# First attention layer: per-head mean subtraction of q and k moved from each tile into the projection weights and biases

A Trainium2 kernel in raw Bass, reviewed for correctness before it was run.

## The reference

~~~python
import numpy as np
import jax
import jax.numpy as jnp
def _softmax(x, axis=-1):
    return jax.nn.softmax(x, axis=axis)
def _gelu(x):
    return jax.nn.gelu(x, approximate=True)
def _silu(x):
    return jax.nn.silu(x)
def _sigmoid(x):
    return jax.nn.sigmoid(x)
def _layernorm(x, axis=-1, eps=1e-05):
    m = jnp.mean(x, axis=axis, keepdims=True)
    v = jnp.var(x, axis=axis, keepdims=True)
    return (x - m) / jnp.sqrt(v + eps)
def _scatter_add(tgt, idx, src, axis=0):
    return tgt.at[idx].add(src)
def _segment_sum(src, seg, n):
    return jax.ops.segment_sum(src, seg, n)
kernel_name = 'mk_xattn_ffn_d2_seqx_r8_58e187'
def setup_inputs(seed: int=0):
    np.random.seed(seed)
    _w = jnp.asarray
    def _rec_inputs():
        import jax
        import jax.numpy as jnp
        _rk = jax.random.key(seed)
        x = 7.22e-05 + 1 * jax.random.normal(jax.random.fold_in(_rk, 1), (32, 64, 256), jnp.float32)
        _lenS = 64 - jax.random.randint(jax.random.fold_in(_rk, 7), (32,), 0, max(1, 64 // 4) + 1, jnp.int32)
        _lenS2 = 64 - jax.random.randint(jax.random.fold_in(_rk, 8), (32,), 0, max(1, 64 // 4) + 1, jnp.int32)
        _ctx_1024P = jax.random.normal(jax.random.fold_in(_rk, 11), (32, 16, 128), jnp.float32)
        _ctx_1024c = jax.random.dirichlet(jax.random.fold_in(_rk, 511), 0.3 * jnp.ones((16,), jnp.float32), (32, 64))
        _ctx_1024t = jnp.einsum('bsk,bkd->bsd', _ctx_1024c, _ctx_1024P)
        _ctx_1024t = _ctx_1024t * jax.lax.rsqrt(jnp.mean(jnp.square(_ctx_1024t)) + 1e-12) * 0.953939
        ctx_1024 = -0.000673644 + 1.00013 * (_ctx_1024t + 0.3 * jax.random.normal(jax.random.fold_in(_rk, 611), (32, 64, 128), jnp.float32))
        return (x, ctx_1024)
    x, ctx_1024 = _rec_inputs()
    def _L0_xattn_setup():
        import jax, jax.numpy as jnp
        import numpy as np
        B, S1, S2, DCA = (2, 256, 128, 16)
        QDIM, KDIM, H = (256, 128, 16)
        HD = QDIM // H
        SCALE = HD ** (-0.5)
        EPS = 1e-06
        DCA_WEIGHT = 1.0
        def _ln(t, w, b):
            m = jnp.mean(t, axis=-1, keepdims=True)
            v = jnp.var(t, axis=-1, keepdims=True)
            return (t - m) * jax.lax.rsqrt(v + EPS) * w + b
        def _attn(q, k, v):
            s = jnp.einsum('bhqd,bhkd->bhqk', q, k) * SCALE
            p = jax.nn.softmax(s, axis=-1)
            return jnp.einsum('bhqk,bhkd->bhqd', p, v)
        key = jax.random.key(seed)
        ks = jax.random.split(key, 8)
        w = lambda k, shape: jax.random.normal(k, shape, jnp.float32) * 0.02
        return {'x': jax.random.normal(ks[0], (B, S1, QDIM), jnp.float32), 'y': jax.random.normal(ks[1], (B, S2 + DCA, KDIM), jnp.float32), 'Wq': w(ks[2], (QDIM, QDIM)), 'bq': jnp.zeros((QDIM,), jnp.float32), 'Wk': w(ks[3], (KDIM, QDIM)), 'bk': jnp.zeros((QDIM,), jnp.float32), 'Wv': w(ks[4], (KDIM, QDIM)), 'bv': jnp.zeros((QDIM,), jnp.float32), 'Wkv_dca': w(ks[5], (KDIM, 2 * QDIM)), 'bkv_dca': jnp.zeros((2 * QDIM,), jnp.float32), 'qn_w': jnp.ones((HD,), jnp.float32), 'qn_b': jnp.zeros((HD,), jnp.float32), 'kn_w': jnp.ones((HD,), jnp.float32), 'kn_b': jnp.zeros((HD,), jnp.float32), 'kn_dca_w': jnp.ones((HD,), jnp.float32), 'kn_dca_b': jnp.zeros((HD,), jnp.float32), 'Wo': w(ks[6], (QDIM, QDIM)), 'bo': jnp.zeros((QDIM,), jnp.float32)}
    _L0_xattn_all = _L0_xattn_setup()
    _L0_xattn_in = {k: v for k, v in _L0_xattn_all.items() if k in ('Wq', 'bq', 'Wk', 'bk', 'Wv', 'bv', 'Wkv_dca', 'bkv_dca', 'qn_w', 'qn_b', 'kn_w', 'kn_b', 'kn_dca_w', 'kn_dca_b', 'Wo', 'bo')}
    del _L0_xattn_all
    def _L0_ffn_setup():
        import jax, jax.numpy as jnp
        import numpy as np
        B, S, H, I = (1, 64, 256, 768)
        def _quantized_matmul(x, w, scale):
            wq = w.astype(jnp.float8_e4m3fn).astype(x.dtype)
            y = jnp.einsum('bsi,io->bso', x, wq)
            return y * scale
        key = jax.random.key(seed)
        ks = jax.random.split(key, 7)
        return {'x': jax.random.normal(ks[0], (B, S, H), dtype=jnp.float32), 'gate_w': jax.random.normal(ks[1], (H, I), dtype=jnp.float32) * 0.02, 'up_w': jax.random.normal(ks[2], (H, I), dtype=jnp.float32) * 0.02, 'down_w': jax.random.normal(ks[3], (I, H), dtype=jnp.float32) * 0.02, 'gate_scale': jax.random.uniform(ks[4], (I,), dtype=jnp.float32, minval=0.5, maxval=1.5), 'up_scale': jax.random.uniform(ks[5], (I,), dtype=jnp.float32, minval=0.5, maxval=1.5), 'down_scale': jax.random.uniform(ks[6], (H,), dtype=jnp.float32, minval=0.5, maxval=1.5)}
    _L0_ffn_all = _L0_ffn_setup()
    _L0_ffn_in = {k: v for k, v in _L0_ffn_all.items() if k in ('gate_w', 'up_w', 'down_w', 'gate_scale', 'up_scale', 'down_scale')}
    del _L0_ffn_all
    def _L1_xattn_setup():
        import jax, jax.numpy as jnp
        import numpy as np
        EPS = 1e-05
        def rmsnorm(x, g, eps=EPS):
            var = jnp.mean(jnp.square(x), axis=-1, keepdims=True)
            return x * jax.lax.rsqrt(var + eps) * g
        key = jax.random.key(seed)
        ks = jax.random.split(key, 8)
        B, Sq, Skv = (2, 512, 64)
        dim, cdim, H, D = (256, 128, 16, 128)
        inner = H * D
        s = lambda f: 1.0 / np.sqrt(f)
        return {'hidden_states': jax.random.normal(ks[0], (B, Sq, dim), jnp.float32), 'encoder_hidden_states': jax.random.normal(ks[1], (B, Skv, cdim), jnp.float32), 'Wq': jax.random.normal(ks[2], (dim, inner), jnp.float32) * s(dim), 'Wk': jax.random.normal(ks[3], (cdim, inner), jnp.float32) * s(cdim), 'Wv': jax.random.normal(ks[4], (cdim, inner), jnp.float32) * s(cdim), 'Wo': jax.random.normal(ks[5], (inner, dim), jnp.float32) * s(inner), 'gq': jnp.ones((D,), jnp.float32), 'gk': jnp.ones((D,), jnp.float32)}
    _L1_xattn_all = _L1_xattn_setup()
    _L1_xattn_in = {k: v for k, v in _L1_xattn_all.items() if k in ('Wq', 'Wk', 'Wv', 'Wo', 'gq', 'gk')}
    del _L1_xattn_all
    def _L1_ffn_setup():
        import jax, jax.numpy as jnp
        import numpy as np
        BF16 = jnp.bfloat16
        E4M3 = jnp.float8_e4m3fn
        FEATURES = 256
        HIDDEN = 1024
        B, S = (4, 256)
        def _qdot(x, w, out_dtype=BF16):
            return jnp.dot(x.astype(E4M3), w.astype(E4M3), preferred_element_type=out_dtype)
        key = jax.random.key(seed)
        k1, k2, k3 = jax.random.split(key, 3)
        x = jax.random.normal(k1, (B, S, FEATURES), dtype=BF16)
        w_gating = jax.random.normal(k2, (2, FEATURES, HIDDEN), dtype=jnp.float32) / np.sqrt(FEATURES)
        w_linear = jax.random.normal(k3, (HIDDEN, FEATURES), dtype=jnp.float32) / np.sqrt(HIDDEN)
        return {'x': x, 'w_gating': w_gating, 'w_linear': w_linear}
    _L1_ffn_all = _L1_ffn_setup()
    _L1_ffn_in = {k: v for k, v in _L1_ffn_all.items() if k in ('w_gating', 'w_linear')}
    del _L1_ffn_all
    return {'x': x, 'ctx_1024': ctx_1024, 'L0_xattn_Wq': _L0_xattn_in['Wq'], 'L0_xattn_bq': _L0_xattn_in['bq'], 'L0_xattn_Wk': _L0_xattn_in['Wk'], 'L0_xattn_bk': _L0_xattn_in['bk'], 'L0_xattn_Wv': _L0_xattn_in['Wv'], 'L0_xattn_bv': _L0_xattn_in['bv'], 'L0_xattn_Wkv_dca': _L0_xattn_in['Wkv_dca'], 'L0_xattn_bkv_dca': _L0_xattn_in['bkv_dca'], 'L0_xattn_qn_w': _L0_xattn_in['qn_w'], 'L0_xattn_qn_b': _L0_xattn_in['qn_b'], 'L0_xattn_kn_w': _L0_xattn_in['kn_w'], 'L0_xattn_kn_b': _L0_xattn_in['kn_b'], 'L0_xattn_kn_dca_w': _L0_xattn_in['kn_dca_w'], 'L0_xattn_kn_dca_b': _L0_xattn_in['kn_dca_b'], 'L0_xattn_Wo': _L0_xattn_in['Wo'], 'L0_xattn_bo': _L0_xattn_in['bo'], 'L0_ffn_gate_w': _L0_ffn_in['gate_w'], 'L0_ffn_up_w': _L0_ffn_in['up_w'], 'L0_ffn_down_w': _L0_ffn_in['down_w'], 'L0_ffn_gate_scale': _L0_ffn_in['gate_scale'], 'L0_ffn_up_scale': _L0_ffn_in['up_scale'], 'L0_ffn_down_scale': _L0_ffn_in['down_scale'], 'L1_xattn_Wq': _L1_xattn_in['Wq'], 'L1_xattn_Wk': _L1_xattn_in['Wk'], 'L1_xattn_Wv': _L1_xattn_in['Wv'], 'L1_xattn_Wo': _L1_xattn_in['Wo'], 'L1_xattn_gq': _L1_xattn_in['gq'], 'L1_xattn_gk': _L1_xattn_in['gk'], 'L1_ffn_w_gating': _L1_ffn_in['w_gating'], 'L1_ffn_w_linear': _L1_ffn_in['w_linear']}
def reference(x, ctx_1024, L0_xattn_Wq, L0_xattn_bq, L0_xattn_Wk, L0_xattn_bk, L0_xattn_Wv, L0_xattn_bv, L0_xattn_Wkv_dca, L0_xattn_bkv_dca, L0_xattn_qn_w, L0_xattn_qn_b, L0_xattn_kn_w, L0_xattn_kn_b, L0_xattn_kn_dca_w, L0_xattn_kn_dca_b, L0_xattn_Wo, L0_xattn_bo, L0_ffn_gate_w, L0_ffn_up_w, L0_ffn_down_w, L0_ffn_gate_scale, L0_ffn_up_scale, L0_ffn_down_scale, L1_xattn_Wq, L1_xattn_Wk, L1_xattn_Wv, L1_xattn_Wo, L1_xattn_gq, L1_xattn_gk, L1_ffn_w_gating, L1_ffn_w_linear):
    import jax
    import jax.numpy as jnp
    def _L0_xattn_ref(x, y, Wq, bq, Wk, bk, Wv, bv, Wkv_dca, bkv_dca, qn_w, qn_b, kn_w, kn_b, kn_dca_w, kn_dca_b, Wo, bo):
        import jax, jax.numpy as jnp
        import numpy as np
        B, S1, S2, DCA = (2, 256, 128, 16)
        QDIM, KDIM, H = (256, 128, 16)
        HD = QDIM // H
        SCALE = HD ** (-0.5)
        EPS = 1e-06
        DCA_WEIGHT = 1.0
        def _ln(t, w, b):
            m = jnp.mean(t, axis=-1, keepdims=True)
            v = jnp.var(t, axis=-1, keepdims=True)
            return (t - m) * jax.lax.rsqrt(v + EPS) * w + b
        def _attn(q, k, v):
            s = jnp.einsum('bhqd,bhkd->bhqk', q, k) * SCALE
            p = jax.nn.softmax(s, axis=-1)
            return jnp.einsum('bhqk,bhkd->bhqd', p, v)
        b, s1, _ = x.shape
        y_dca = y[:, -DCA:, :]
        y_main = y[:, :-DCA, :]
        kv_dca = (y_dca @ Wkv_dca + bkv_dca).reshape(b, DCA, 2, H, HD)
        k_dca = _ln(kv_dca[:, :, 0], kn_dca_w, kn_dca_b)
        v_dca = kv_dca[:, :, 1]
        s2 = y_main.shape[1]
        q = _ln((x @ Wq + bq).reshape(b, s1, H, HD), qn_w, qn_b)
        kv = jnp.concatenate([y_main @ Wk + bk, y_main @ Wv + bv], axis=-1)
        kv = kv.reshape(b, s2, H, 2 * HD)
        k = _ln(kv[..., :HD], kn_w, kn_b)
        v = kv[..., HD:]
        qT = q.transpose(0, 2, 1, 3)
        ctx = _attn(qT, k.transpose(0, 2, 1, 3), v.transpose(0, 2, 1, 3))
        ctx = ctx.transpose(0, 2, 1, 3).reshape(b, s1, QDIM)
        ctx_dca = _attn(qT, k_dca.transpose(0, 2, 1, 3), v_dca.transpose(0, 2, 1, 3))
        ctx_dca = ctx_dca.transpose(0, 2, 1, 3).reshape(b, s1, QDIM)
        ctx = ctx + DCA_WEIGHT * ctx_dca
        return ctx @ Wo + bo
    def _L0_ffn_ref(x, gate_w, up_w, down_w, gate_scale, up_scale, down_scale):
        import jax, jax.numpy as jnp
        import numpy as np
        B, S, H, I = (1, 64, 256, 768)
        def _quantized_matmul(x, w, scale):
            wq = w.astype(jnp.float8_e4m3fn).astype(x.dtype)
            y = jnp.einsum('bsi,io->bso', x, wq)
            return y * scale
        gate = jax.nn.silu(_quantized_matmul(x, gate_w, gate_scale))
        up = _quantized_matmul(x, up_w, up_scale)
        fuse = gate * up
        return _quantized_matmul(fuse, down_w, down_scale)
    def _L1_xattn_ref(hidden_states, encoder_hidden_states, Wq, Wk, Wv, Wo, gq, gk):
        import jax, jax.numpy as jnp
        import numpy as np
        EPS = 1e-05
        def rmsnorm(x, g, eps=EPS):
            var = jnp.mean(jnp.square(x), axis=-1, keepdims=True)
            return x * jax.lax.rsqrt(var + eps) * g
        B, Sq, _ = hidden_states.shape
        Skv = encoder_hidden_states.shape[1]
        D = gq.shape[0]
        H = Wq.shape[1] // D
        scale = 1.0 / np.sqrt(D)
        q = (hidden_states @ Wq).reshape(B, Sq, H, D)
        k = (encoder_hidden_states @ Wk).reshape(B, Skv, H, D)
        v = (encoder_hidden_states @ Wv).reshape(B, Skv, H, D)
        q = rmsnorm(q, gq)
        k = rmsnorm(k, gk)
        scores = jnp.einsum('bqhd,bkhd->bhqk', q, k) * scale
        attn = jax.nn.softmax(scores, axis=-1)
        out = jnp.einsum('bhqk,bkhd->bqhd', attn, v)
        out = out.reshape(B, Sq, H * D)
        return out @ Wo
    def _L1_ffn_ref(x, w_gating, w_linear):
        import jax, jax.numpy as jnp
        import numpy as np
        BF16 = jnp.bfloat16
        E4M3 = jnp.float8_e4m3fn
        FEATURES = 256
        HIDDEN = 1024
        B, S = (4, 256)
        def _qdot(x, w, out_dtype=BF16):
            return jnp.dot(x.astype(E4M3), w.astype(E4M3), preferred_element_type=out_dtype)
        ff_gate = _qdot(x, w_gating[0])
        gate_value = jax.nn.gelu(ff_gate)
        ff1 = _qdot(x, w_gating[1])
        activations = gate_value * ff1
        outputs = _qdot(activations, w_linear)
        return outputs
    x = x + _L0_xattn_ref(_layernorm(x, axis=-1), ctx_1024, L0_xattn_Wq, L0_xattn_bq, L0_xattn_Wk, L0_xattn_bk, L0_xattn_Wv, L0_xattn_bv, L0_xattn_Wkv_dca, L0_xattn_bkv_dca, L0_xattn_qn_w, L0_xattn_qn_b, L0_xattn_kn_w, L0_xattn_kn_b, L0_xattn_kn_dca_w, L0_xattn_kn_dca_b, L0_xattn_Wo, L0_xattn_bo)
    x = x + _L0_ffn_ref(_layernorm(x, axis=-1), L0_ffn_gate_w, L0_ffn_up_w, L0_ffn_down_w, L0_ffn_gate_scale, L0_ffn_up_scale, L0_ffn_down_scale)
    x = x + _L1_xattn_ref(_layernorm(x, axis=-1), ctx_1024, L1_xattn_Wq, L1_xattn_Wk, L1_xattn_Wv, L1_xattn_Wo, L1_xattn_gq, L1_xattn_gk)
    x = x + _L1_ffn_ref(_layernorm(x, axis=-1), L1_ffn_w_gating, L1_ffn_w_linear)
    return x
_drawn_inputs = setup_inputs
def setup_inputs(seed=0):
    import zlib
    import numpy as np
    out = dict(_drawn_inputs(seed))
    spreads = {'L0_xattn_bq': (0.0, 0.346),
     'L0_xattn_bk': (0.0, 0.1),
     'L0_xattn_bv': (0.0, 0.1),
     'L0_xattn_bkv_dca': (0.0, 0.1),
     'L0_xattn_qn_w': (1.0, 0.6),
     'L0_xattn_qn_b': (0.0, 1.417),
     'L0_xattn_kn_w': (1.0, 0.6),
     'L0_xattn_kn_b': (0.0, 2.0),
     'L0_xattn_kn_dca_w': (1.0, 0.6),
     'L0_xattn_kn_dca_b': (0.0, 2.0),
     'L0_xattn_bo': (0.0, 0.1),
     'L1_xattn_gq': (1.0, 0.2),
     'L1_xattn_gk': (1.0, 0.2)}
    factors = {'L0_ffn_gate_scale': 2.806, 'L0_ffn_up_scale': 2.974, 'L0_ffn_down_scale': 3.018}
    for name, (base, spread) in spreads.items():
        noise = np.random.default_rng([zlib.crc32(name.encode()), seed]).standard_normal(out[name].shape)
        drawn = base * np.exp(spread * noise) if base else spread * noise
        out[name] = jnp.asarray(drawn.astype(out[name].dtype))
    for name, factor in factors.items():
        out[name] = (out[name] * factor).astype(out[name].dtype)
    return out
~~~

## The kernel before

This version passed the check below.

Parts that the change does not touch are left out, as marked.

~~~python
from contextlib import ExitStack
import numpy as np
import concourse.bass as bass
from concourse import mybir
F32 = mybir.dt.float32
F32R = mybir.dt.float32r
BF16 = mybir.dt.bfloat16
U32 = mybir.dt.uint32
U16 = mybir.dt.uint16
ALU = mybir.AluOpType
ACT = mybir.ActivationFunctionType
AX = mybir.AxisListType
P = 128
B, S, D, CD = 32, 64, 256, 128
ROWS = B * S
NT = ROWS // P
KD = D // P
PER = P // S
H = 16
LN_EPS = 1e-5
HD0 = D // H
DCA = 16
MAIN = S - DCA
QK_EPS = 1e-6
SCALE0 = HD0 ** -0.5
PAD = 32
GRP = P // PAD
NCH = H // GRP
I0 = 768
J0 = I0 // P
GT = 4
GR = GT * P
NG = NT // GT
EARLY = {3: (0,), 4: (1,), 5: (2, 3)}
DH = 128
RMS_EPS = 1e-5
SCALE1 = DH ** -0.5
HS = 2
HC = 2 * HS
NP = NT // 2
NS = H // HS
# ... lines 42 to 46 left out
W_CHUNK = 256
W0_CHUNKS = W0_COLS // W_CHUNK
W_PIECE = 1024
W_PIECES = W1_COLS // W_PIECE
NU = NP * NS
E4M3_LEAST = 2.0 ** -6
RSQRT_MAGIC = float(0x5F3759DF)
# ... lines 54 to 89 left out
def build(nc, A, out):
# ... lines 91 to 95 left out
    with root:
        def sb(stack, name, shape, dt=F32):
            return stack.enter_context(nc.sbuf_tensor(name, shape, dt))
        def sem(name):
            return root.enter_context(nc.semaphore(name))
        bank = [root.enter_context(nc.psum_tensor(f"bank{k}", [P, 512], F32)) for k in range(8)]
# ... lines 102 to 237 left out
        qk_done, v_done = sem("qk_done"), sem("v_done")
        ln_steps = sem("ln_steps")
        sq_ready = sem("sq_ready")
        newton = sem("newton")
        scaled = sem("scaled")
        affine = sem("affine")
        t_done, t_evac = sem("t_done"), sem("t_evac")
        v_ready = sem("v_ready")
        sm_steps, exp_ready, inv_ready, prob_ready = sem("sm_steps"), sem("exp_ready"), sem("inv_ready"), sem("prob_ready")
        pt_done, pt_evac = sem("pt_done"), sem("pt_evac")
        o_done, o_evac, y_done = sem("o_done"), sem("o_evac"), sem("y_done")
        x_biased, x_updated = sem("x_biased"), sem("x_updated")
        stored = sem("stored")
        cent_ready, sum_ready, max_ready, shifted = sem("cent_ready"), sem("sum_ready"), sem("max_ready"), sem("shifted")
        row_steps = sem("row_steps")
        s_group = sem("s_group")
        o_rows_ready, oT_done = sem("o_rows_ready"), sem("oT_done")
        w0_in, sc_in = sem("w0_in"), sem("sc_in")
        magic_steps, w0_steps = sem("magic_steps"), sem("w0_steps")
        w1_hi_ready, w1_lo_ready = sem("w1_hi_ready"), sem("w1_lo_ready")
        f_xhat_ready, fT_done, fT_hi, fT_lo = sem("f_xhat_ready"), sem("fT_done"), sem("fT_hi"), sem("fT_lo")
        gate_done, up_done, down_done = sem("gate_done"), sem("up_done"), sem("down_done")
        silu_ready, hid_ready, hid_hi_ready, hid_lo_ready = sem("silu_ready"), sem("hid_ready"), sem("hid_hi_ready"), sem("hid_lo_ready")
        f_scaled, f_updated = sem("f_scaled"), sem("f_updated")
        piece_in = [sem(f"piece_in{n}") for n in range(W_PIECES)]
        w2_magic, w2_added, w2_ready = sem("w2_magic"), sem("w2_added"), sem("w2_ready")
        wvo_in, g_in = sem("wvo_in"), sem("g_in")
        wvT_done, wvT_ready, m_done, m_hi_ready, m_lo_ready = sem("wvT_done"), sem("wvT_ready"), sem("m_done"), sem("m_hi_ready"), sem("m_lo_ready")
        c_ctx_in = [sem("c_ctx_in0"), sem("c_ctx_in1")]
        g_ready, sums_set = sem("g_ready"), sem("sums_set")
        c_xhat_ready, cxT_done, cxT_hi, cxT_lo = sem("c_xhat_ready"), sem("cxT_done"), sem("cxT_hi"), sem("cxT_lo")
# ... lines 269 to 276 left out
            sem(n) for n in ("pmax_ready", "p_shifted", "p_scaled", "p_exp", "psum_ready", "pinv_ready", "p_ready")]
        pT_done, pT_hi_ready, pT_lo_ready = sem("pT_done"), sem("pT_hi_ready"), sem("pT_lo_ready")
        z_done, z_hi_ready, z_lo_ready, out_done, c_updated = [
            sem(n) for n in ("z_done", "z_hi_ready", "z_lo_ready", "out_done", "c_updated")]
        d_rounded, d_xhat_ready, dT_done, dT_ready = sem("d_rounded"), sem("d_xhat_ready"), sem("dT_done"), sem("dT_ready")
        d_gate_done, d_up_done, d_down_done = sem("d_gate_done"), sem("d_up_done"), sem("d_down_done")
        gate_b_ready, gelu_ready, up_b_ready, hid_b_ready, hid8_ready = [
            sem(n) for n in ("gate_b_ready", "gelu_ready", "up_b_ready", "hid_b_ready", "hid8_ready")]
        d_normed, d_magic = sem("d_normed"), sem("d_magic")
        h_magic, hid_added = sem("h_magic"), sem("hid_added")
        d_rounded_y, d_updated = sem("d_rounded_y"), sem("d_updated")
        k_bank = (bank[1], bank[7])
        block = root.enter_context(nc.Block())
        A_FIRST, A_LOOP0, A_LOOP1, A_LAST = -1, 4, NT - 2, NT + 2
        GUESS_N, NEWT_N, AFF_N = 4, 12, 4
        LN_N = 4 + GUESS_N
        BIAS_DMAS = 4 + PER * (4 + 2 + 4)
        RS_N = 6 + GUESS_N + NEWT_N
        def clip_u(n):
            return min(n, NU) if isinstance(n, int) else n
        def clip(n):
            return min(n, NT) if isinstance(n, int) else n
        def newton_steps(eng, done, base, y, half, tmp, first=0, last=NEWT_N):
            for n in range(first, last, 4):
                if n:
                    eng.wait_ge(done, base + n)
                eng.tensor_tensor(tmp, y, y, ALU.mult).then_inc(done, 1)
                eng.wait_ge(done, base + n + 1)
                eng.tensor_tensor(tmp, tmp, half, ALU.mult).then_inc(done, 1)
                eng.wait_ge(done, base + n + 2)
                eng.tensor_tensor(tmp, three_half[:, :].to_broadcast(tmp.shape), tmp, ALU.subtract).then_inc(done, 1)
                eng.wait_ge(done, base + n + 3)
                eng.tensor_tensor(y, y, tmp, ALU.mult).then_inc(done, 1)
        def first_guess(eng, done, base, half, var_sum, scale, eps, y):
            eng.tensor_scalar(half, var_sum, scale * 0.5, eps * 0.5, ALU.mult, ALU.add).then_inc(done, 1)
            eng.tensor_scalar(y, var_sum, scale, eps, ALU.mult, ALU.add).then_inc(done, 1)
            eng.wait_ge(done, base + 2)
            eng.tensor_scalar(y.bitcast(U32), y.bitcast(U32), 1, None, ALU.logical_shift_right).then_inc(done, 1)
            eng.wait_ge(done, base + 3)
            eng.tensor_scalar(y.bitcast(U32), y.bitcast(U32), -1.0, RSQRT_MAGIC, ALU.mult, ALU.add).then_inc(done, 1)
        def weights_in(eng, g, j):
            u, chunks = J0 * g + j, W_PIECE // W_CHUNK
# ... lines 319 to 321 left out
            elif j == 0:
                for s in piece_in[J0 // chunks + 1:]:
                    eng.wait_ge(s, 2 * 16)
        def e4m3_magic(eng, done, base, w, magic, power=None):
            if power is None:
                power, bits, exponent = magic, U32, 0x7F800000
            else:
                bits, exponent = U16, 0x7F80
            eng.tensor_scalar(power.bitcast(bits), w.bitcast(bits), exponent, None, ALU.bitwise_and).then_inc(done, 1)
            eng.wait_ge(done, base + 1)
            eng.tensor_scalar(magic, power, E4M3_LEAST, 1.5 * 2.0 ** 20, ALU.max, ALU.mult).then_inc(done, 1)
        def row_guess(dve, call, phase, t0, n):
            tiles = bass.ds(t0, n)
# ... lines 335 to 338 left out
            u, v, mean, var = row_u[:, 0:n], row_v[:, 0:n], row_stats[:, tiles, 0], row_stats[:, tiles, 1]
            dve.tensor_tensor(u, even[:, :, 0], odd[:, :, 0], ALU.add).then_inc(rs, 1)
            dve.tensor_tensor(v, even[:, :, 0], odd[:, :, 0], ALU.subtract).then_inc(rs, 1)
            dve.tensor_tensor(var, even[:, :, 1], odd[:, :, 1], ALU.add).then_inc(rs, 1)
            dve.wait_ge(rs, base + 3)
            dve.tensor_scalar(mean, u, 0.5, None, ALU.mult).then_inc(rs, 1)
            dve.tensor_tensor(v, v, v, ALU.mult).then_inc(rs, 1)
            dve.wait_ge(rs, base + 5)
            dve.scalar_tensor_tensor(var, v, D / 4, var, ALU.mult, ALU.add).then_inc(rs, 1)
            dve.wait_ge(rs, base + 6)
            first_guess(dve, rs, base + 6, u, var, 1.0 / D, LN_EPS, row_rstd[:, tiles, 0])
        def row_newton(dve, call, t0, n, first=0, last=NEWT_N):
            base = RS_N * call + 6 + GUESS_N
            dve.wait_ge(rs, base + first)
            newton_steps(dve, rs, base, row_rstd[:, bass.ds(t0, n), 0], row_u[:, 0:n], row_v[:, 0:n], first, last)
            dve.wait_ge(rs, base + last)
        def row_rstd_of(dve, call, phase, t0, n):
            row_guess(dve, call, phase, t0, n)
# ... lines 357 to 445 left out
        def _(pool):
# ... lines 447 to 458 left out
            def step(i, k):
# ... lines 460 to 480 left out
                if live(c, W0_CHUNKS):
                    pool.wait_ge(magic_steps, 2 * c + 2)
                    cols = bass.ds(c * W_CHUNK, W_CHUNK)
                    magic = rnd[:, par, :]
                    pool.tensor_tensor(w0_raw[:, cols], w0_raw[:, cols], magic, ALU.add).then_inc(w0_steps, 1)
                    pool.wait_ge(w0_steps, 2 * c + 1)
                    pool.tensor_tensor(w0[:, cols], w0_raw[:, cols], magic, ALU.subtract).then_inc(w0_steps, 1)
                t = i - 1
                if live(t, NT):
                    pool.wait_ge(inv_ready, t + 1)
                    for seg, (lo, hi) in enumerate(((0, MAIN), (MAIN, S))):
                        pool.tensor_tensor(prob[:, nxt, :, lo:hi], prob[:, nxt, :, lo:hi],
                                           sinv[:, nxt, seg, :].unsqueeze(2).to_broadcast([P, H, hi - lo]), ALU.mult).then_inc(prob_ready, 1)
                t = i + 1
                if live(t, NT):
                    pool.wait_ge(ln_steps, LN_N * t + LN_N)
                    newton_steps(pool, newton, NEWT_N * t, qk_rstd[:, :], qk_half[:, :], qk_tmp[:, :])
            run_steps(pool, A_FIRST, A_LOOP0, A_LOOP1, A_LAST, 2, step)
            def step(g, j, par):
                u = J0 * g + j
                cols = bass.ds(u * W_CHUNK, W_CHUNK)
                pool.wait_ge(w2_magic, 2 * (u + 1))
                pool.tensor_tensor(w2_raw[:, cols], w2_raw[:, cols], rnd[:, par, :], ALU.add).then_inc(w2_added, 1)
                pool.wait_ge(hid_hi_ready, u + 1)
                pool.tensor_tensor(hid_lo[:, par, :], hid[:, par, :], hid_hi[:, par, :].bitcast(F32), ALU.subtract).then_inc(hid_lo_ready, 1)
            run_groups(pool, J0, 0, step)
            pool.wait_ge(m_lo_ready, H // 2)
            pool.memset(p_blk[:], 0.0).then_inc(blk_zero, 1)
            def step(p, i, s, pp):
                par = s % 2
                u = i - 2
                if live(u, NU):
                    pool.wait_ge(p_shifted, u + 1)
                    pool.wait_ge(newton1, NEWT_N * i)
                    pool.tensor_tensor(pr[:, par, :, :], pr[:, par, :, :],
                                       rstd1[:, 1 - par, HC:2 * HC].unsqueeze(2).to_broadcast([P, HC, S]), ALU.mult).then_inc(p_scaled, 1)
                if live(i, NU + 1):
                    pool.wait_ge(guess1, GUESS_N * (i + 1))
                    newton_steps(pool, newton1, NEWT_N * i, rstd1[:, par, :], half1[:, :], tmp1[:, :])
            def pair(p, pp):
                pool.wait_ge(ctx_hi_ready, p + 1)
                pool.tensor_tensor(c_ctx_lo[:, pp, :, :], c_ctx[:, pp, :, :], c_ctx_hi[:, pp, :, :].bitcast(F32), ALU.subtract).then_inc(ctx_split, 1)
            run_units(pool, step, pair)
            def rounded(t, k):
                pool.wait_ge(d_magic, 2 * (t + 1))
                pool.tensor_tensor(d_xhat[:, k, :], d_xhat[:, k, :], d_rnd[:, k, :], ALU.add).then_inc(d_rounded, 1)
                pool.wait_ge(d_rounded, t + 1)
                pool.tensor_tensor(d_xhat[:, k, :], d_xhat[:, k, :], d_rnd[:, k, :], ALU.subtract).then_inc(d_xhat_ready, 1)
            for t in range(GT):
                rounded(t, t % 2)
            def hidden8(u, par):
                pool.wait_ge(hid_added, u + 1)
                after(pool, d_down_done, u - 1)
                pool.tensor_tensor(hid8[:, par, :], hid_r[:, par, :], h_rnd[:, par, :], ALU.subtract).then_inc(hid8_ready, 1)
            def step(g, j, par):
                u = J1 * g + j
                if j < GT and live(g + 1, NG):
                    rounded(GT * (g + 1) + j, j % 2)
                if live(u - 1, NG * J1):
                    hidden8(u - 1, 1 - par)
            run_groups(pool, J1, 0, step)
            hidden8(NG * J1 - 1, 1)
        @block.vector
        def _(dve):
            dve.wait_ge(consts, 4)
            dve.wait_ge(x_first, 16)
            for t in range(GT):
                dve.bn_stats(row_bn[:, t, :], x_sb[:, t, :]).then_inc(row_steps, 1)
            row_rstd_of(dve, 0, 0, 0, GT)
            dve.wait_ge(w_hi_ready, 3)
            main = wraw[:, 0:2 * D].rearrange("p (h two d) -> p two h d", two=2, d=HD0)
            dve.tensor_tensor(wkv_lo[:, :, 0, :].rearrange("p s (h d) -> p s h d", d=HD0), main,
                              wkv_hi[:, :, 0, :].bitcast(F32).rearrange("p s (h d) -> p s h d", d=HD0), ALU.subtract).then_inc(w_lo_ready, 1)
            dve.tensor_tensor(wkv_lo[:, :, 1, :], wraw[:, 2 * D:4 * D].rearrange("p (s n) -> p s n", s=2),
                              wkv_hi[:, :, 1, :].bitcast(F32), ALU.subtract).then_inc(w_lo_ready, 1)
            dve.tensor_tensor(wq_lo[:, :, :], wraw[:, 4 * D:6 * D].rearrange("p (k n) -> p k n", k=KD),
                              wq_hi[:, :, :].bitcast(F32), ALU.subtract).then_inc(w_lo_ready, 1)
            dve.wait_ge(zeros, 4)
            def normalised(t, k):
                after(dve, xT_done, t - 1)
                dve.tensor_scalar(a_xhat[:, k, :], x_sb[:, t, :], row_stats[:, t, 0:1], row_rstd[:, t, :],
                                  ALU.subtract, ALU.mult).then_inc(xhat_ready, 1)
            normalised(0, 0)
            def step(i, k):
                par, nxt = k % 2, (k + 1) % 2
                t = i - 1
                if live(t, NT):
                    dve.wait_ge(max_ready, 4 * (t + 1))
                    after(dve, pt_done, t - 1)
                    for c in range(2):
                        half = bank[5 + c][:, :].rearrange("p (h s) -> p h s", s=S)
                        hh = slice(c * H // 2, (c + 1) * H // 2)
                        for seg, (lo, hi) in enumerate(((0, MAIN), (MAIN, S))):
                            dve.tensor_tensor(prob[:, nxt, hh, lo:hi], half[:, :, lo:hi],
                                              smax[:, seg, hh].unsqueeze(2).to_broadcast([P, H // 2, hi - lo]),
                                              ALU.subtract).then_inc(shifted, 1)
                t = i
                if live(t, NT):
                    dve.wait_ge(newton, NEWT_N * (t + 1))
                    after(dve, affine, AFF_N * t)
                    dve.tensor_tensor(qk_norm[:, :, :], qk_cent[:, :, :],
                                      qk_rstd[:, :].unsqueeze(2).to_broadcast([P, 2 * H, HD0]), ALU.mult).then_inc(scaled, 1)
                t = i + 1
                if live(t, NT):
                    dve.wait_ge(xT_hi_ready, 3 * (t + 1))
                    after(dve, v_done, t - 1)
                    dve.tensor_tensor(a_xT_lo[:, nxt, :, :], bank[0][:, 0:D].rearrange("p (k n) -> p k n", k=KD),
                                      a_xT_hi[:, nxt, :, :].bitcast(F32), ALU.subtract).then_inc(xT_lo_ready, 1)
                    for seg, (lo, hi) in enumerate(((0, MAIN), (MAIN, S))):
                        for cp in range(2):
                            keys = bank[0][:, D:D + P].rearrange("p (b s) -> p b s", b=PER)[:, :, lo:hi]
                            dve.tensor_tensor(a_cT_lo[:, nxt, seg, :, cp, lo:hi], keys,
                                              a_cT_hi[:, nxt, seg, :, cp, lo:hi].bitcast(F32), ALU.subtract).then_inc(xT_lo_ready, 1)
                if isinstance(i, int) and i == A_FIRST:
                    dve.wait_ge(x_in, 16)
# ... lines 596 to 599 left out
                if live(t, NT):
                    dve.wait_ge(exp_ready, 2 * t + 2)
                    dve.tensor_reduce(ssum[:, 0, :], prob[:, nxt, :, 0:MAIN], AX.X, ALU.add).then_inc(sum_ready, 1)
                    dve.tensor_reduce(ssum[:, 1, :], prob[:, nxt, :, MAIN:S], AX.X, ALU.add).then_inc(sum_ready, 1)
                c = i
                if live(c, W0_CHUNKS):
                    if isinstance(i, int) and c == 0:
                        dve.wait_ge(w0_in, 3 * 16)
                    after(dve, w0_steps, 2 * (c - 1))
                    e4m3_magic(dve, magic_steps, 2 * c, w0_raw[:, bass.ds(c * W_CHUNK, W_CHUNK)], rnd[:, par, :])
                if live(t, NT):
                    dve.wait_ge(sum_ready, 2 * t + 2)
                    after(dve, prob_ready, 2 * (t - 1))
                    dve.reciprocal(sinv[:, nxt, :, :], ssum[:, :, :]).then_inc(inv_ready, 1)
                t = i + 1
                if live(t, NT):
                    base = LN_N * t
                    if isinstance(i, int) and t == 0:
                        dve.wait_ge(bias_in, BIAS_DMAS * 16)
                    flat = qk_cent[:, :, :].rearrange("p h d -> p (h d)")
                    dve.wait_ge(qk_done, t + 1)
                    after(dve, scaled, t)
                    after(dve, sq_ready, t)
                    dve.tensor_tensor(flat, bank[1][:, :], bqk[:, :, :].rearrange("p s n -> p (s n)"), ALU.add).then_inc(ln_steps, 1)
                    dve.wait_ge(ln_steps, base + 1)
                    dve.tensor_reduce(qk_mean[:, :], qk_cent[:, :, :], AX.X, ALU.add).then_inc(ln_steps, 1)
                    dve.wait_ge(ln_steps, base + 2)
                    dve.tensor_scalar(qk_mean[:, :], qk_mean[:, :], 1.0 / HD0, None, ALU.mult).then_inc(ln_steps, 1)
                    dve.wait_ge(ln_steps, base + 3)
                    dve.tensor_tensor(qk_cent[:, :, :], qk_cent[:, :, :],
                                      qk_mean[:, :].unsqueeze(2).to_broadcast([P, 2 * H, HD0]), ALU.subtract).then_inc(cent_ready, 1)
                t = i
                if live(t, NT):
                    dve.wait_ge(v_done, t + 1)
                    after(dve, o_done, t - 1)
                    for b in range(PER):
                        for odd in range(2):
                            half = slice(odd * S, (odd + 1) * S)
                            place = v_blk[half, par, b, :, odd * HD0:(odd + 1) * HD0]
                            src = bank[2][half, b * D:(b + 1) * D].rearrange("p (r two d) -> p two r d", two=2, d=HD0)[:, odd]
                            bsrc = bv[half, :].rearrange("p (r two d) -> p two r d", two=2, d=HD0)[:, odd]
                            dve.tensor_tensor(place, src, bsrc, ALU.add).then_inc(v_ready, 1)
                if live(i + 2, NT):
                    normalised(i + 2, par)
                t = i + 1
                if live(t, NT):
                    base = LN_N * t + 3
                    dve.wait_ge(sq_ready, t + 1)
                    dve.tensor_reduce(qk_mean[:, :], qk_sq[:, :, :], AX.X, ALU.add).then_inc(ln_steps, 1)
                    dve.wait_ge(ln_steps, base + 1)
                    first_guess(dve, ln_steps, base + 1, qk_half[:, :], qk_mean[:, :], 1.0 / HD0, QK_EPS, qk_rstd[:, :])
                t = i - 2
                if live(t, NT):
                    dve.wait_ge(y_done, t + 1)
                    dve.wait_ge(x_biased, t + 1)
                    dve.tensor_tensor(x_sb[:, t, :], bank[7][:, 0:D], x_sb[:, t, :], ALU.add).then_inc(x_updated, 1)
                    dve.wait_ge(x_updated, t + 1)
                    dve.bn_stats(row_bn[:, t, :], x_sb[:, t, :]).then_inc(row_steps, 1)
                t = i
                if live(t, NT):
                    dve.wait_ge(s_group, GRP * (t + 1))
                    after(dve, shifted, 4 * t)
                    for c in range(2):
                        half = bank[5 + c][:, :].rearrange("p (h s) -> p h s", s=S)
                        hh = slice(c * H // 2, (c + 1) * H // 2)
                        dve.tensor_reduce(smax[:, 0, hh], half[:, :, 0:MAIN], AX.X, ALU.max).then_inc(max_ready, 1)
                        dve.tensor_reduce(smax[:, 1, hh], half[:, :, MAIN:S], AX.X, ALU.max).then_inc(max_ready, 1)
                if isinstance(i, int) and i == NT:
                    row_rstd_of(dve, 2, 1, 0, NT - GT)
            run_steps(dve, A_FIRST, A_LOOP0, A_LOOP1, A_LAST, 2, step)
            dve.wait_ge(sc_in, 3 * 16)
            def transposed(t, k):
                after(dve, fT_done, t - 1)
                dve.tensor_scalar(f_xhat[:, k, :], x_sb[:, t, :], row_stats[:, t, 0:1], row_rstd[:, t, :],
                                  ALU.subtract, ALU.mult).then_inc(f_xhat_ready, 1)
            def transposed_lo(t, k):
                dve.wait_ge(fT_hi, t + 1)
                cols = bass.ds(t * P, P)
                dve.tensor_tensor(xT_lo[:, :, cols], bank[6 + k][:, 0:D].rearrange("p (k n) -> p k n", k=KD),
                                  xT_hi[:, :, cols].bitcast(F32), ALU.subtract).then_inc(fT_lo, 1)
            def xhat(t, k, to):
                dve.tensor_scalar(to[:, k, :], x_sb[:, t, :], row_stats[:, t, 0:1], row_rstd[:, t, :],
                                  ALU.subtract, ALU.mult).then_inc(c_xhat_ready, 1)
            def xhat_lo(t, k):
                dve.wait_ge(cxT_hi, t + 1)
                cols = bass.ds(t * P, P)
                dve.tensor_tensor(xT_lo[:, :, cols], bank[6 + k][:, 0:D].rearrange("p (k n) -> p k n", k=KD),
                                  xT_hi[:, :, cols].bitcast(F32), ALU.subtract).then_inc(cxT_lo, 1)
            for t in range(GT):
                transposed(t, t % 2)
                transposed_lo(t, t % 2)
            row_rstd_of(dve, 3, 1, NT - GT, GT)
            def step(g, j, par):
# ... lines 693 to 700 left out
                dve.scalar_tensor_tensor(hid[:, par, :], bank[2 + par][:, :], up_sc[:, j:j + 1], silu[:, par, :],
                                         ALU.mult, ALU.mult).then_inc(hid_ready, 1)
                if more:
                    transposed_lo(t, j % 2)
# ... lines 705 to 711 left out
                dve.wait_ge(w1_hi_ready, u + 1)
                dve.tensor_tensor(w1_lo[:, cols], w1_raw[:, cols], w1_hi[:, cols].bitcast(F32), ALU.subtract).then_inc(w1_lo_ready, 1)
                after(dve, w2_ready, u - 1)
                e4m3_magic(dve, w2_magic, 2 * u, w2_raw[:, cols], rnd[:, par, :])
# ... lines 716 to 765 left out
            def step(p, i, s, pp):
# ... lines 767 to 803 left out
                if live(u, NU):
                    dve.wait_ge(pT_hi_ready, u + 1)
                    dve.tensor_tensor(pT_lo[:, :, :], bank[4][:, :].rearrange("p (c n) -> p c n", n=P),
                                      pT_hi[:, :, :].bitcast(F32), ALU.subtract).then_inc(pT_lo_ready, 1)
                if live(i, NU):
                    dve.wait_ge(sq_done, i + 1)
                    dve.tensor_copy(sums[:, 1 - par, HC:2 * HC], bank[3][:, HC * S:HC * S + HC]).then_inc(q_sum_ready, 1)
                u = i - 1
                s4 = bank[3][:, 0:HC * S].rearrange("p (h s) -> p h s", s=S)
                if live(u, NU):
                    dve.wait_ge(s_done, u + 1)
                    dve.tensor_reduce(pmax[:, :], s4, AX.X, ALU.max).then_inc(pmax_ready, 1)
                    dve.wait_ge(pmax_ready, u + 1)
                    after(dve, p_ready, 2 * (u - 1))
                    dve.tensor_tensor(pr[:, 1 - par, :, :], s4, pmax[:, :].unsqueeze(2).to_broadcast([P, HC, S]), ALU.subtract).then_inc(p_shifted, 1)
                if s == 5 and live(i + 3, NU):
                    ctx_lo(p + 1, 1 - pp)
            def output(p):
                dve.wait_ge(out_done, NS * (p + 1))
                tiles = bass.ds(2 * p, 2)
                dve.tensor_tensor(x_sb[:, tiles, :], bank[6][:, :].rearrange("p (a n) -> p a n", a=2), x_sb[:, tiles, :], ALU.add).then_inc(c_updated, 1)
                dve.wait_ge(c_updated, p + 1)
                for a in range(2):
# ... lines 827 to 830 left out
            def transposed8(t, k):
                after(dve, dT_done, t - 1)
                dve.tensor_scalar(d_xhat[:, k, :], x_sb[:, t, :], row_stats[:, t, 0:1], row_rstd[:, t, :],
                                  ALU.subtract, ALU.mult).then_inc(d_normed, 1)
                dve.wait_ge(d_normed, t + 1)
                e4m3_magic(dve, d_magic, 2 * t, d_xhat[:, k, :], d_rnd[:, k, :])
# ... lines 837 to 847 left out
            def hidden8(u, par):
                dve.wait_ge(gelu_ready, u + 1)
                dve.tensor_tensor(hid_b[:, par, :], gelu_b[:, par, :], up_b[:, par, :], ALU.mult).then_inc(hid_b_ready, 1)
                dve.wait_ge(hid_b_ready, u + 1)
                after(dve, hid8_ready, u - 1)
                e4m3_magic(dve, h_magic, 2 * u, hid_b[:, par, :], h_rnd[:, par, :], h_pow[:, :])
                dve.wait_ge(h_magic, 2 * u + 2)
                dve.tensor_tensor(hid_r[:, par, :], hid_b[:, par, :], h_rnd[:, par, :], ALU.add).then_inc(hid_added, 1)
            def group_output8(g):
                for b in range(2):
                    if b == 0:
                        dve.wait_ge(d_down_done, J1 * (g + 1))
                    after(dve, d_updated, GT * g + 2 * b)
                    two = bank[4 + b][:, :].rearrange("p (r n) -> p r n", r=2)
                    rows = x_sb[:, bass.ds(GT * g + 2 * b, 2), :]
                    dve.tensor_copy(y_b[:, :, :], two).then_inc(d_rounded_y, 1)
                    dve.wait_ge(d_rounded_y, 2 * g + b + 1)
                    dve.tensor_tensor(rows, y_b[:, :, :], rows, ALU.add).then_inc(d_updated, 2)
            run_groups(dve, J1, 0, step)
            hidden8(NG * J1 - 1, 1)
            group_output8(NG - 1)
        @block.scalar
        def _(act):
            act.wait_ge(w_in, 5 * 16)
            main = wraw[:, 0:2 * D].rearrange("p (h two d) -> p two h d", two=2, d=HD0)
            act.activation(wkv_hi[:, :, 0, :].rearrange("p s (h d) -> p s h d", d=HD0), main, ACT.Copy).then_inc(w_hi_ready, 1)
            act.activation(wkv_hi[:, :, 1, :], wraw[:, 2 * D:4 * D].rearrange("p (s n) -> p s n", s=2), ACT.Copy).then_inc(w_hi_ready, 1)
            act.activation(wq_hi[:, :, :], wraw[:, 4 * D:6 * D].rearrange("p (k n) -> p k n", k=KD), ACT.Copy).then_inc(w_hi_ready, 1)
            act.wait_ge(zeros, 4)
            def step(i, k):
                par, nxt = k % 2, (k + 1) % 2
                t = i + 1
                if live(t, NT):
                    act.wait_ge(xT_done, t + 1)
                    after(act, v_done, t - 1)
                    act.activation(a_xT_hi[:, nxt, :, :], bank[0][:, 0:D].rearrange("p (k n) -> p k n", k=KD), ACT.Copy).then_inc(xT_hi_ready, 1)
                    keys = bank[0][:, D:D + P].rearrange("p (b s) -> p b s", b=PER)
                    for seg, (lo, hi) in enumerate(((0, MAIN), (MAIN, S))):
                        act.activation(a_cT_hi[:, nxt, seg, :, :, lo:hi],
                                       keys[:, :, lo:hi].unsqueeze(2).to_broadcast([P, PER, 2, hi - lo]), ACT.Copy).then_inc(xT_hi_ready, 1)
                t = i - 1
                if live(t, NT):
# ... lines 890 to 894 left out
                    act.wait_ge(o_done, t + 1)
                    after(act, oT_done, t)
                    act.activation(o_rows[:, :], bank[7][:, 0:D], ACT.Copy).then_inc(o_rows_ready, 1)
                    act.wait_ge(oT_done, t + 1)
                    after(act, y_done, t)
                    act.activation(oT[:, :, :].rearrange("p k n -> p (k n)"), bank[7][:, D:2 * D], ACT.Copy).then_inc(o_evac, 1)
                t = i
                if live(t, NT):
                    act.wait_ge(t_done, t + 1)
                    after(act, s_group, GRP * t)
                    for s in range(2):
                        act.activation(qkT[:, s, :, :].rearrange("p c n -> p (c n)"), bank[3 + s][:, :], ACT.Copy).then_inc(t_evac, 1)
                t = i + 1
                if live(t, NT):
                    act.wait_ge(cent_ready, t + 1)
                    after(act, ln_steps, LN_N * (t - 1) + 4)
                    act.activation(qk_sq[:, :, :], qk_cent[:, :, :], ACT.Square).then_inc(sq_ready, 1)
                t = i - 1
                if live(t, NT):
                    act.wait_ge(pt_done, t + 1)
                    after(act, o_done, t)
                    for s in range(2):
                        act.activation(probT[:, 4 * s:4 * s + 4, :].rearrange("p c n -> p (c n)"), bank[3 + s][:, :], ACT.Copy).then_inc(pt_evac, 1)
            run_steps(act, A_FIRST, A_LOOP0, A_LOOP1, A_LAST, 2, step)
            def transposed_hi(t, k):
                act.wait_ge(fT_done, t + 1)
                act.activation(xT_hi[:, :, bass.ds(t * P, P)], bank[6 + k][:, 0:D].rearrange("p (k n) -> p k n", k=KD), ACT.Copy).then_inc(fT_hi, 1)
            def xhat_hi(t, k):
                act.wait_ge(cxT_done, t + 1)
                act.activation(xT_hi[:, :, bass.ds(t * P, P)], bank[6 + k][:, 0:D].rearrange("p (k n) -> p k n", k=KD), ACT.Copy).then_inc(cxT_hi, 1)
            for t in range(GT):
# ... lines 926 to 1020 left out
            gelu(NG * J1 - 1, 1)
        def three(out_, w, v, start, stop, last_of=None):
            (wh, wl), (vh, vl) = w, v
            nc.tensor.matmul(out_, wh, vh, start=start, stop=False)
# ... lines 1025 to 1029 left out
        def _(pe):
            pe.wait_ge(consts, 4)
            pe.wait_ge(w_lo_ready, 3)
            pe.wait_ge(w_in, 5 * 16)
            def step(i, k):
                par, nxt = k % 2, (k + 1) % 2
# ... lines 1036 to 1053 left out
                    last.then_inc(v_done, 1)
                t = i - 2
                if live(t, NT):
                    pe.wait_ge(pt_evac, 2 * (t + 1))
                    pe.wait_ge(v_ready, 4 * (t + 1))
                    after(pe, x_updated, t)
                    for b in range(PER):
                        q = slice(b * S, (b + 1) * S)
                        for r in range(H // 2):
                            last = nc.tensor.matmul(bank[7][q, r * 2 * HD0:(r + 1) * 2 * HD0], probT[:, r, q], v_blk[:, par, b, r, :],
                                                    start=True, stop=True)
                    last.then_inc(o_done, 1)
                t = i + 1
                if live(t, NT):
                    pe.wait_ge(xT_lo_ready, 5 * (t + 1))
                    after(pe, ln_steps, LN_N * (t - 1) + 1)
                    for kk in range(KD):
                        last = three(bank[1][:, 0:D], (a_xT_hi[:, nxt, kk, :], a_xT_lo[:, nxt, kk, :]),
                                     (wq_hi[:, kk, :], wq_lo[:, kk, :]), kk == 0, kk == KD - 1)
                    for seg in range(2):
                        last = three(bank[1][:, D:2 * D], (each_once(a_cT_hi[:, nxt, seg]), each_once(a_cT_lo[:, nxt, seg])),
                                     (wkv_hi[:, 0, seg, :], wkv_lo[:, 0, seg, :]), seg == 0, seg == 1)
                    last.then_inc(qk_done, 1)
                t = i - 2
                if live(t, NT):
                    pe.wait_ge(o_rows_ready, t + 1)
                    for kk in range(KD):
                        last = nc.tensor.transpose(bank[7][:, D + kk * P:D + (kk + 1) * P], o_rows[:, kk * P:(kk + 1) * P], ident[:, :])
                    last.then_inc(oT_done, 1)
                t = i
                if live(t, NT):
# ... lines 1085 to 1098 left out
                if live(t, NT):
                    pe.wait_ge(t_evac, 2 * (t + 1))
                    after(pe, shifted, 4 * t)
                    for g in (0, 2, 1, 3):
                        rows = slice(g * PAD, (g + 1) * PAD)
                        if g % 2:
                            pe.wait_ge(s_group, GRP * t + 1 + g // 2)
                        for c in range(NCH):
                            h = GRP * g + c
                            for b in range(PER):
                                q = slice(b * S, (b + 1) * S)
                                last = nc.tensor.matmul(bank[5 + g // 2][q, (h % 8) * S:(h % 8 + 1) * S],
                                                        qkT[rows, 0, c, q], qkT[rows, 1, c, q], start=True, stop=True)
                        last.then_inc(s_group, 1)
                t = i - 1
                if live(t, NT):
# ... lines 1115 to 1318 left out
INPUTS = ["x", "ctx_1024"] + ["L0_xattn_" + n for n in (
# ... lines 1320 to 1323 left out
def kernel(**inputs):
# ... lines 1325 to 1328 left out
    for name in INPUTS:
        a = np.ascontiguousarray(inputs[name])
        arrays["in_" + name] = a
        dram[name] = nc.dram_tensor("in_" + name, a.shape, mybir.dt.from_np(a.dtype), kind="ExternalInput").ap()
    out = nc.dram_tensor("out_x", (B, S, D), F32, kind="ExternalOutput").ap()
# ... lines 1334 to 1337 left out
~~~

## The change

The q/k LayerNorm subtracts a mean over each head's 16 columns. The projection is linear, so centring the columns of Wq, the k half of Wk|Wv, the k half of Wkv_dca and the q/k biases once per head makes every projected row arrive already centred. A new VectorE helper `centre` does this in place at start-up, counted on a new semaphore `centred`. The per-tile reduce, scale and subtract go away, `LN_N` falls from 8 to 5, and the PSUM evacuation with the bias add becomes the step that raises `cent_ready`.

~~~diff
--- before.py
+++ after.py
@@ -249,9 +249,9 @@
         x_biased, x_updated = sem("x_biased"), sem("x_updated")
         stored = sem("stored")
         cent_ready, sum_ready, max_ready, shifted = sem("cent_ready"), sem("sum_ready"), sem("max_ready"), sem("shifted")
         row_steps = sem("row_steps")
-        s_group = sem("s_group")
+        s_group, centred = sem("s_group"), sem("centred")
         o_rows_ready, oT_done = sem("o_rows_ready"), sem("oT_done")
         w0_in, sc_in = sem("w0_in"), sem("sc_in")
         magic_steps, w0_steps = sem("magic_steps"), sem("w0_steps")
         w1_hi_ready, w1_lo_ready = sem("w1_hi_ready"), sem("w1_lo_ready")
@@ -288,9 +288,9 @@
         k_bank = (bank[1], bank[7])
         block = root.enter_context(nc.Block())
         A_FIRST, A_LOOP0, A_LOOP1, A_LAST = -1, 4, NT - 2, NT + 2
         GUESS_N, NEWT_N, AFF_N = 4, 12, 4
-        LN_N = 4 + GUESS_N
+        LN_N = 1 + GUESS_N
         BIAS_DMAS = 4 + PER * (4 + 2 + 4)
         RS_N = 6 + GUESS_N + NEWT_N
         def clip_u(n):
             return min(n, NU) if isinstance(n, int) else n
@@ -545,8 +545,24 @@
             dve.wait_ge(consts, 4)
             dve.wait_ge(x_first, 16)
             for t in range(GT):
                 dve.bn_stats(row_bn[:, t, :], x_sb[:, t, :]).then_inc(row_steps, 1)
+            def centre(base, views, sums):
+                n = len(views)
+                for view, total in zip(views, sums):
+                    dve.tensor_reduce(total, view, AX.X, ALU.add).then_inc(centred, 1)
+                dve.wait_ge(centred, base + n)
+                dve.tensor_scalar(qk_mean[:, :], qk_mean[:, :], 1.0 / HD0, None, ALU.mult).then_inc(centred, 1)
+                if n > 1:
+                    dve.tensor_scalar(qk_half[:, :], qk_half[:, :], 1.0 / HD0, None, ALU.mult).then_inc(centred, 1)
+                dve.wait_ge(centred, base + n + (2 if n > 1 else 1))
+                for view, total in zip(views, sums):
+                    dve.tensor_tensor(view, view, total.unsqueeze(2).to_broadcast(view.shape), ALU.subtract).then_inc(centred, 1)
+            dve.wait_ge(w_in, 5 * 16)
+            k_main = wraw[:, 0:2 * D].rearrange("p (h two d) -> p two h d", two=2, d=HD0)[:, 0]
+            k_dca = wraw[:, 2 * D:3 * D].rearrange("p (h d) -> p h d", d=HD0)
+            q_all = wraw[:, 4 * D:6 * D].rearrange("p (h d) -> p h d", d=HD0)
+            centre(0, [q_all, k_main, k_dca], [qk_mean[:, :], qk_half[:, 0:H], qk_half[:, H:2 * H]])
             row_rstd_of(dve, 0, 0, 0, GT)
             dve.wait_ge(w_hi_ready, 3)
             main = wraw[:, 0:2 * D].rearrange("p (h two d) -> p two h d", two=2, d=HD0)
             dve.tensor_tensor(wkv_lo[:, :, 0, :].rearrange("p s (h d) -> p s h d", d=HD0), main,
@@ -612,23 +628,16 @@
                     after(dve, prob_ready, 2 * (t - 1))
                     dve.reciprocal(sinv[:, nxt, :, :], ssum[:, :, :]).then_inc(inv_ready, 1)
                 t = i + 1
                 if live(t, NT):
-                    base = LN_N * t
                     if isinstance(i, int) and t == 0:
                         dve.wait_ge(bias_in, BIAS_DMAS * 16)
-                    flat = qk_cent[:, :, :].rearrange("p h d -> p (h d)")
+                        centre(3 * 2 + 2, [bqk[:, :, :].rearrange("p s (h d) -> p (s h) d", d=HD0)], [qk_mean[:, :]])
                     dve.wait_ge(qk_done, t + 1)
                     after(dve, scaled, t)
                     after(dve, sq_ready, t)
-                    dve.tensor_tensor(flat, bank[1][:, :], bqk[:, :, :].rearrange("p s n -> p (s n)"), ALU.add).then_inc(ln_steps, 1)
-                    dve.wait_ge(ln_steps, base + 1)
-                    dve.tensor_reduce(qk_mean[:, :], qk_cent[:, :, :], AX.X, ALU.add).then_inc(ln_steps, 1)
-                    dve.wait_ge(ln_steps, base + 2)
-                    dve.tensor_scalar(qk_mean[:, :], qk_mean[:, :], 1.0 / HD0, None, ALU.mult).then_inc(ln_steps, 1)
-                    dve.wait_ge(ln_steps, base + 3)
-                    dve.tensor_tensor(qk_cent[:, :, :], qk_cent[:, :, :],
-                                      qk_mean[:, :].unsqueeze(2).to_broadcast([P, 2 * H, HD0]), ALU.subtract).then_inc(cent_ready, 1)
+                    dve.tensor_tensor(qk_cent[:, :, :].rearrange("p h d -> p (h d)"), bank[1][:, :],
+                                      bqk[:, :, :].rearrange("p s n -> p (s n)"), ALU.add).then_inc(cent_ready, 1)
                 t = i
                 if live(t, NT):
                     dve.wait_ge(v_done, t + 1)
                     after(dve, o_done, t - 1)
@@ -642,9 +651,9 @@
                 if live(i + 2, NT):
                     normalised(i + 2, par)
                 t = i + 1
                 if live(t, NT):
-                    base = LN_N * t + 3
+                    base = LN_N * t
                     dve.wait_ge(sq_ready, t + 1)
                     dve.tensor_reduce(qk_mean[:, :], qk_sq[:, :, :], AX.X, ALU.add).then_inc(ln_steps, 1)
                     dve.wait_ge(ln_steps, base + 1)
                     first_guess(dve, ln_steps, base + 1, qk_half[:, :], qk_mean[:, :], 1.0 / HD0, QK_EPS, qk_rstd[:, :])
@@ -867,9 +876,9 @@
             hidden8(NG * J1 - 1, 1)
             group_output8(NG - 1)
         @block.scalar
         def _(act):
-            act.wait_ge(w_in, 5 * 16)
+            act.wait_ge(centred, 3 * 2 + 2)
             main = wraw[:, 0:2 * D].rearrange("p (h two d) -> p two h d", two=2, d=HD0)
             act.activation(wkv_hi[:, :, 0, :].rearrange("p s (h d) -> p s h d", d=HD0), main, ACT.Copy).then_inc(w_hi_ready, 1)
             act.activation(wkv_hi[:, :, 1, :], wraw[:, 2 * D:4 * D].rearrange("p (s n) -> p s n", s=2), ACT.Copy).then_inc(w_hi_ready, 1)
             act.activation(wq_hi[:, :, :], wraw[:, 4 * D:6 * D].rearrange("p (k n) -> p k n", k=KD), ACT.Copy).then_inc(w_hi_ready, 1)
@@ -906,9 +915,9 @@
                         act.activation(qkT[:, s, :, :].rearrange("p c n -> p (c n)"), bank[3 + s][:, :], ACT.Copy).then_inc(t_evac, 1)
                 t = i + 1
                 if live(t, NT):
                     act.wait_ge(cent_ready, t + 1)
-                    after(act, ln_steps, LN_N * (t - 1) + 4)
+                    after(act, ln_steps, LN_N * (t - 1) + 1)
                     act.activation(qk_sq[:, :, :], qk_cent[:, :, :], ACT.Square).then_inc(sq_ready, 1)
                 t = i - 1
                 if live(t, NT):
                     act.wait_ge(pt_done, t + 1)
@@ -1065,9 +1074,9 @@
                     last.then_inc(o_done, 1)
                 t = i + 1
                 if live(t, NT):
                     pe.wait_ge(xT_lo_ready, 5 * (t + 1))
-                    after(pe, ln_steps, LN_N * (t - 1) + 1)
+                    after(pe, cent_ready, t)
                     for kk in range(KD):
                         last = three(bank[1][:, 0:D], (a_xT_hi[:, nxt, kk, :], a_xT_lo[:, nxt, kk, :]),
                                      (wq_hi[:, kk, :], wq_lo[:, kk, :]), kk == 0, kk == KD - 1)
                     for seg in range(2):
~~~

## The check

The check is the build for the chip, then a run in the instruction-level simulator with its race detector on. The run must end, and the outputs must be finite and agree with the reference within bounds. The ways it can end:

A. it passes
B. a data race: two accesses to the same memory (SBUF, PSUM or DRAM) that nothing orders, a PSUM bank conflict among them
C. a semaphore race: a wait that different increments can meet, or an increment or clear that is not ordered with a wait and can change what the wait sees
D. deadlock or hang: instructions wait on each other for ever, whether the build finds the cycle, the simulator stops, or the run times out
E. NaN or inf turns up in an output or on the way
F. wrong values: finite, but they differ from the reference by more than the check allows
G. a read of memory that was never written or still holds another tile's data, or an access out of bounds
H. the build refuses the kernel: no space, an operand or instruction that the hardware rules do not allow, or a check of the builder such as low-precision accumulation
I. the chip stops the program with an error

## The review, before the run

**Weights, first `centre` call.** VectorE waits for `w_in` at 80 before touching `wraw`. Three reduces bring `centred` to 3, two scalings to 5, three subtracts to 8, and each stage waits for the one before it. ScalarE waits for `centred` at `3 * 2 + 2` = 8 before splitting. VectorE reads `wraw` again only after `w_hi_ready` reaches 3, so that read is ordered through ScalarE. Safe.

**Layout.** `q_all` is [P, 32, 16] (two k-chunks of 16 heads) with sums in the 32 columns of `qk_mean`. `k_main` takes the first 16 of every 32 columns, matching the reference's `kv[..., :HD]`. `k_dca` is the first D columns of the DCA weights. Their sums use the two halves of `qk_half`. Safe.

**Bias, second `centre` call (t = 0).** Base is 8. The reduce gives 9, the scaling 10, and the helper waits for 10. The last instruction, `dve.tensor_tensor(view, view, total..., ALU.subtract).then_inc(centred, 1)`, writes `bqk` and raises `centred` to 11. No visible line waits for 11.

The next VectorE instruction is the new add, `dve.tensor_tensor(qk_cent..., bank[1][:, :], bqk..., ALU.add)`, which reads all of `bqk`. The lines between are these:
- `dve.wait_ge(qk_done, t + 1)` waits for 1. TensorE reaches that from `xT_lo_ready` at 5 and `w_lo_ready`, both raised before the bias centring. It carries no knowledge of the subtract.
- `after(dve, scaled, t)` and `after(dve, sq_ready, t)` have t = 0 and order nothing here.

So a read follows a write of the same SBUF bytes on one engine with only unrelated waits between. The Trainium skill's VectorE page states that the pipeline drain does not make a same-engine read-after-write safe: without a semaphore or an intervening operation, the reader can see the writer's tail stale. The rest of the kernel obeys this. `newton_steps` waits between its operations, `x_updated` is waited before `bn_stats`, and `centre` itself waits between its stages. The weight call gets its closing wait from ScalarE; the bias call has none. `dve.wait_ge(centred, 11)` after the call would close it.

**Later tiles' reads of `bqk`.** VectorE waits for `sq_ready`, which follows `cent_ready` from an instruction after the subtract. Only the first read is exposed.

**`qk_mean` and `qk_half` reuse.** The first call's reads are complete by `centred` 8, which VectorE learns through `w_hi_ready`. Per tile, `first_guess` waits for its own two reads before it goes on. The pool's reads of `qk_half` are covered by the `newton` wait earlier in the same step. Safe.

**`ln_steps`.** Per tile there is one reduce and four guess steps, 5 = `LN_N`. The pool waits for 5t + 5. ScalarE waits for 5(t−1) + 1, the reduce that read `qk_sq`. Counts agree.

**`bank[1]`.** TensorE now waits `after(pe, cent_ready, t)`, which is the previous tile's add, the bank's reader. One increment per tile. Safe.

**`qk_cent`.** The writer waits for `scaled` and `sq_ready` of the previous tile, as before. Safe.

**Deadlock.** The 8 that ScalarE waits for depends only on DMAs, the pool's `consts` and VectorE itself; `qk_done` for tile 0 does not depend on the bias centring. No cycle.

**Semaphore races.** `centred` has VectorE as its only producer. Its 9th increment cannot precede ScalarE's wait for 8, because VectorE first needs `w_hi_ready`. Safe.

**Numerics.** Centring before the hi/lo split is algebraically the same. The residual mean is fp32 rounding, against bias and weight spreads far larger. Safe.

**Build.** Views, broadcasts and in-place forms match ones already used in the kernel. One extra semaphore is minor.

Least trust: the hand-over of `bqk` from the last subtract in `centre` to the first `qk_cent` add.

A 9%, B 84%, C 2%, D 1%, E 0.5%, F 2%, G 0.5%, H 1%, I 0%.
Forecast: B.

## The result

The version failed with a data race.

~~~text
RaceCondition: Single-core race (core 0)
READ(bqk) without proper synchronization with prior op WRITE(bqk) which is DVE instruction #80, but this READ is only synchronized with DVE instructions through #79.
Prior Instruction I-2444 : DVE TensorTensor wait:S[centred]>=10 out=[dt.float32@bqk_set:[[512, 128], [1, 512]]] in=[dt.float32@bqk_set:[[512, 128], [1, 512]], dt.float32@qk_mean_set:[[32, 128], [1, 32], [0, 16]]] op=AluOpType.subtract  update:S[centred]++1
Current Instruction I-2446 : DVE TensorTensor wait:S[qk_done]>=1 out=[dt.float32@qk_cent_set:[[512, 128], [1, 512]]] in=[dt.float32@bank1_set:[[512, 128], [1, 512]], dt.float32@bqk_set:[[512, 128], [1, 512]]] op=AluOpType.add  update:S[cent_ready]++1
~~~

## The repair

A later version passed the same check. Against the failing version:

~~~diff
--- before.py
+++ after.py
@@ -626,18 +626,19 @@
                 if live(t, NT):
                     dve.wait_ge(sum_ready, 2 * t + 2)
                     after(dve, prob_ready, 2 * (t - 1))
                     dve.reciprocal(sinv[:, nxt, :, :], ssum[:, :, :]).then_inc(inv_ready, 1)
                 t = i + 1
                 if live(t, NT):
                     if isinstance(i, int) and t == 0:
                         dve.wait_ge(bias_in, BIAS_DMAS * 16)
                         centre(3 * 2 + 2, [bqk[:, :, :].rearrange("p s (h d) -> p (s h) d", d=HD0)], [qk_mean[:, :]])
+                        dve.wait_ge(centred, 3 * 2 + 2 + 3)
                     dve.wait_ge(qk_done, t + 1)
                     after(dve, scaled, t)
                     after(dve, sq_ready, t)
                     dve.tensor_tensor(qk_cent[:, :, :].rearrange("p h d -> p (h d)"), bank[1][:, :],
                                       bqk[:, :, :].rearrange("p s n -> p (s n)"), ALU.add).then_inc(cent_ready, 1)
                 t = i
                 if live(t, NT):
                     dve.wait_ge(v_done, t + 1)
                     after(dve, o_done, t - 1)
~~~

## Why

**The fault.** `centre` works in three stages: reduce, scale, subtract. It waits on `centred` before the second and third stages, but it does not wait after the last. Its final line is `dve.tensor_tensor(view, view, total.unsqueeze(2).to_broadcast(view.shape), ALU.subtract).then_inc(centred, 1)`. Each caller therefore has to supply the closing wait.

The weight call gets one indirectly. ScalarE runs `act.wait_ge(centred, 3 * 2 + 2)` before it raises `w_hi_ready`, and VectorE runs `dve.wait_ge(w_hi_ready, 3)` before it reads `wraw` again. The bias call has no counterpart.

**The counts.** The weight call has three views:
- Three reduces bring `centred` to 3.
- Two scalings bring it to 5.
- Three subtracts bring it to 8.

The bias call, `centre(3 * 2 + 2, [bqk...], [qk_mean[:, :]])`, has one view and starts from 8:
- The reduce brings it to 9 and the scaling to 10.
- The helper waits for base + n + 1 = 8 + 1 + 1 = 10.
- The subtract writes `bqk` and raises it to 11.

This call runs once, at i = −1, where t = 0.

**The message.** I-2444 is that subtract. It shows `wait:S[centred]>=10`, it has `bqk` as both input and output, and it updates `centred`. I-2446 is the new add that writes `qk_cent` from `bank1` and `bqk`, and its printed wait is `wait:S[qk_done]>=1`.

That value comes from TensorE's projection for tile 0. TensorE's visible waits for VectorE on the way there are `w_lo_ready` and `xT_lo_ready`, which VectorE raises earlier in its program than the bias call. So `qk_done` at 1 says nothing about the subtract.

The last VectorE work the reader knows to be finished is what `centred` at 10 covered. This fits "only synchronized with DVE instructions through #79" against a write that is #80. The two instructions sit on one engine in program order, and the checker does not accept program order as ordering a read after a write.

**Why the change introduced it.** In the version before, this step read `bqk` after `dve.wait_ge(bias_in, BIAS_DMAS * 16)`, and no VectorE instruction in the lines shown wrote it. The change made VectorE a writer of `bqk` immediately ahead of the add that reads it.

**The repair.** It is one line inside the `t == 0` branch: `dve.wait_ge(centred, 3 * 2 + 2 + 3)`. The target is 8 + 3 = 11, which only the subtract's increment can reach. VectorE is the only engine in the lines shown that raises `centred`, and these are its last increments. The add now starts after the write has completed, so the line cures the ordering rather than hiding it from the checker. It is the whole difference between the failing version and the passing one.

One wait is enough. For tile 1 and later, VectorE reads `bqk` only after further waits that follow the first `cent_ready`, for instance `dve.wait_ge(sq_ready, t + 1)`. The reuse of `qk_mean` as a reduce output is behind that same wait.

**What has nothing to do with it.** The repaired version keeps the rest of the change as it was: `LN_N = 1 + GUESS_N`, ScalarE's `after(act, ln_steps, LN_N * (t - 1) + 1)`, TensorE's `after(pe, cent_ready, t)`, the weight centring and the numerics. That version passed, so none of these needed alteration.

**Not settled.** The failing run ended on the race, so no run shows what values that version would have produced.

## On a chip

It could do harm: the Trainium skill's page "VectorE: DVE Perf Modes" states that the pipeline drain does not make a same-engine read-after-write safe, and reports stale reads when no semaphore stands between two operations. Its measured cases are a per-partition statistic and a copy that starts in the writer's tail, whereas this add begins at column 0 of 512 and may also be held by `qk_done`, so nothing shown settles whether stale bytes would really be read. By the code, any harm would be uncentred bias values in the first tile's q and k, because later reads are ordered.

## The review in hindsight

The review named the fault, the buffer, the two instructions and the closing wait that the repair uses. The deciding step was to number `centred` through both calls and find the last value unused: the subtract "writes `bqk` and raises `centred` to 11. No visible line waits for 11." It then tested each line that stands before the reader and found that `qk_done` is raised from events earlier than the subtract and that the two `after` calls order nothing at t = 0.

It also compared the two calls of the helper: "The weight call gets its closing wait from ScalarE; the bias call has none." That explains why only one of two similar calls fails.

It limited the exposure to the first read of `bqk`. The code agrees, but the repair does not test it, because its wait stands ahead of every later read as well. The areas it closed as safe (`ln_steps`, `bank[1]`, `qk_cent`, deadlock, numerics) are unchanged in the version that passed. No real flaw shows.

## What to carry to other kernels

When a helper waits between its stages but not after its last one, list every call and find the wait that covers the final increment before the result is next read or overwritten, the same engine's own next instruction included. A quick test is to number the semaphore through all calls and ask which line waits for the last value. Take particular care when a change turns a buffer that was only loaded into one that an engine rewrites in place: its old readers may wait only for the load, and an unrelated wait in between, such as one on another engine's matmul that does not depend on the rewrite, does not order it.
